# Weight-transpose pipeline cut into eight-tile double-buffered turns, with an early Sigmoid on the scalar engine

A Trainium2 kernel in raw Bass, reviewed for correctness before it was run.

## The reference

~~~python
import numpy as np
import jax
import jax.numpy as jnp
def _softmax(x, axis=-1):
    return jax.nn.softmax(x, axis=axis)
def _gelu(x):
    return jax.nn.gelu(x, approximate=True)
def _silu(x):
    return jax.nn.silu(x)
def _sigmoid(x):
    return jax.nn.sigmoid(x)
def _layernorm(x, axis=-1, eps=1e-05):
    m = jnp.mean(x, axis=axis, keepdims=True)
    v = jnp.var(x, axis=axis, keepdims=True)
    return (x - m) / jnp.sqrt(v + eps)
def _scatter_add(tgt, idx, src, axis=0):
    return tgt.at[idx].add(src)
def _segment_sum(src, seg, n):
    return jax.ops.segment_sum(src, seg, n)
kernel_name = 'mk_rec_standalone_d1_rec_r8_160355'
def setup_inputs(seed: int=0):
    np.random.seed(seed)
    _w = jnp.asarray
    def _rec_inputs():
        import jax
        import jax.numpy as jnp
        _rk = jax.random.key(seed)
        r_x = jax.random.bernoulli(jax.random.fold_in(_rk, 1), 0.0009984, (512, 10202)).astype(jnp.float32)
        return r_x
    r_x = _rec_inputs()
    def _L0_rec_setup():
        import jax, jax.numpy as jnp
        import numpy as np
        VOCAB = 10202
        DIM = 32
        BATCH = 512
        key = jax.random.key(seed)
        k1, k2 = jax.random.split(key)
        x = (jax.random.uniform(k1, (BATCH, VOCAB), dtype=jnp.float32) < 0.001).astype(jnp.float32)
        w = jax.random.normal(k2, (VOCAB, DIM), dtype=jnp.float32) * 0.05
        b = jnp.zeros((DIM,), dtype=jnp.float32)
        return {'x': x, 'w': w, 'b': b}
    _L0_rec_all = _L0_rec_setup()
    _L0_rec_in = {k: v for k, v in _L0_rec_all.items() if k in ('w', 'b')}
    del _L0_rec_all
    return {'r_x': r_x, 'L0_rec_w': _L0_rec_in['w'], 'L0_rec_b': _L0_rec_in['b']}
def reference(r_x, L0_rec_w, L0_rec_b):
    import jax
    import jax.numpy as jnp
    def _L0_rec_ref(x, w, b):
        import jax, jax.numpy as jnp
        import numpy as np
        VOCAB = 10202
        DIM = 32
        BATCH = 512
        h = jax.nn.sigmoid(x @ w + b)
        y_pred = jax.nn.sigmoid(h @ w.T)
        return y_pred
    y = _L0_rec_ref(r_x, L0_rec_w, L0_rec_b)
    return y
_drawn_inputs = setup_inputs
def setup_inputs(seed=0):
    import zlib
    import numpy as np
    out = dict(_drawn_inputs(seed))
    spreads = {'L0_rec_b': (0.0, 2.0)}
    factors = {'r_x': 8.0}
    for name, (base, spread) in spreads.items():
        noise = np.random.default_rng([zlib.crc32(name.encode()), seed]).standard_normal(out[name].shape)
        drawn = base * np.exp(spread * noise) if base else spread * noise
        out[name] = jnp.asarray(drawn.astype(out[name].dtype))
    for name, factor in factors.items():
        out[name] = (out[name] * factor).astype(out[name].dtype)
    return out
~~~

## The kernel before

This version passed the check below.

~~~python
from contextlib import ExitStack
import concourse.bass as bass
from concourse import mybir
P = 128
GROUPS = 4
D = 32
PARTS = 3
BATCH, VOCAB = 512, 10202
HALVES = 2
HB = BATCH // HALVES
TILES = -(-VOCAB // P)
FULL = TILES - 1
TAIL = VOCAB - FULL * P
CHUNK = 8
CHUNKS = TILES // CHUNK
BANK = 512
PAIR = 2
PAIR_BUFFERS = 2
ROUND = 2 * PAIR * BANK
ROUNDS = -(-VOCAB // ROUND)
PAIRS = ROUND // (PAIR * BANK)
TURN = ROUND // P
BTILES = HB // P
SLOTS = BTILES * ROUNDS
SPLIT_STEPS = 4
assert CHUNKS * CHUNK == TILES == ROUNDS * TURN
F32 = mybir.dt.float32
BF16 = mybir.dt.bfloat16
ALU = mybir.AluOpType
ACT = mybir.ActivationFunctionType
def autoencoder(nc, x_main, x_tail, w_main, w_tail, bias, y):
    with ExitStack() as ctx:
        def sb(name, shape, dt=F32):
            return ctx.enter_context(nc.sbuf_tensor(name, shape, dt))
        def psum(name, shape):
            return ctx.enter_context(nc.psum_tensor(name, shape, F32))
        def sem(name):
            return ctx.enter_context(nc.semaphore(name))
        x_sb = sb("x_sb", [P, CHUNKS, CHUNK * HB])
        y_sb = sb("y_sb", [P, SLOTS, ROUND])
        w_sb = sb("w_sb", [P, TILES * D])
        w_rest = sb("w_rest", [P, TURN, D])
        w_parts = sb("w_parts", [P, TURN, PARTS * D], BF16)
        wT_parts = sb("wT_parts", [PARTS * D, TILES * P], BF16)
        partial_sb = sb("partial_sb", [P, HB])
        h_sb = sb("h_sb", [PARTS * D, HB])
        h_rest = sb("h_rest", [PARTS * D, HB])
        h_parts = sb("h_parts", [PARTS * D, PARTS, HB], BF16)
        bias_sb = sb("bias_sb", [PARTS * D, 1])
        ident = sb("ident", [P, P], BF16)
        join = sb("join", [P, PARTS * D])
        logits_ps = psum("logits_ps", [P, PAIR_BUFFERS, PAIR, BANK])
        turned_ps = psum("turned_ps", [P, PAIR * BANK])
        partial_ps = psum("partial_ps", [P, BANK])
        total_ps = psum("total_ps", [P, BANK])
        w_loaded = sem("w_loaded")
        w_tail_loaded = sem("w_tail_loaded")
        w_tail_cleared = sem("w_tail_cleared")
        bias_loaded = sem("bias_loaded")
        x_loaded = [sem(f"x_loaded{c}") for c in range(CHUNKS)]
        masks_cleared = sem("masks_cleared")
        masks_step = sem("masks_step")
        w_split = sem("w_split")
        w_parts_free = sem("w_parts_free")
        turned_free = sem("turned_free")
        x_free = sem("x_free")
        partial_copied = sem("partial_copied")
        total_ready = sem("total_ready")
        h_ready = sem("h_ready")
        h_split = sem("h_split")
        logits_ready = sem("logits_ready")
        logits_free = sem("logits_free")
        y_stored = [sem(f"y_stored{q}") for q in range(ROUNDS)]
        MASK_STEPS = 1 + GROUPS
        X_DMAS = [1] * (CHUNKS - 1) + [2]
        block = ctx.enter_context(nc.Block())
        @block.sync
        def _(sp):
            sp.dma_start(w_sb[:, 0:FULL * D], w_main[:, :]).then_inc(w_loaded, 16)
            sp.sem_inc(x_free, CHUNKS)
            with sp.Fori(0, HALVES) as half:
                for c in range(CHUNKS):
                    sp.wait_ge(x_free, half * CHUNKS + (c + 1))
                    first, last = c * CHUNK, min((c + 1) * CHUNK, FULL)
                    sp.dma_start(x_sb[:, c, 0:(last - first) * HB],
                                 x_main[half, :, first * HB:last * HB]).then_inc(x_loaded[c], 16)
                sp.dma_start(x_sb[0:TAIL, CHUNKS - 1, (CHUNK - 1) * HB:CHUNK * HB],
                             x_tail[half, :, :]).then_inc(x_loaded[CHUNKS - 1], 16)
            for half in range(HALVES):
                with sp.Fori(0, BTILES) as btile:
                    for q in range(ROUNDS):
                        width = min(ROUND, VOCAB - q * ROUND)
                        sp.wait_ge(logits_free, PAIR_BUFFERS + half * SLOTS * PAIRS
                                   + btile * (ROUNDS * PAIRS) + (q + 1) * PAIRS)
                        sp.dma_start(y[half, btile, :, q * ROUND:q * ROUND + width],
                                     y_sb[:, btile * ROUNDS + q, 0:width]).then_inc(y_stored[q], 16)
            for q in range(ROUNDS):
                sp.wait_ge(y_stored[q], 16 * HALVES * BTILES)
        @block.gpsimd
        def _(pool):
            pool.memset(w_sb[:, FULL * D:TILES * D], 0.0).then_inc(w_tail_cleared, 1)
            pool.memset(ident[:, :], 0.0).then_inc(masks_cleared, 1)
            pool.memset(join[:, :], 0.0).then_inc(masks_cleared, 1)
            pool.wait_ge(masks_cleared, 2)
            pool.affine_select(out=ident[:, :], in_=ident[:, :], compare_op=ALU.not_equal, fill=1.0,
                               base=0, pattern=[[-1, P]], channel_multiplier=1).then_inc(masks_step, 1)
            join_v = join[:, :].rearrange("p (g d) -> p g d", g=PARTS)
            for g in range(GROUPS):
                pool.wait_ge(masks_step, g + 1)
                pool.affine_select(out=join_v, in_=join_v, compare_op=ALU.not_equal, fill=1.0,
                                   base=-g * D, pattern=[[0, PARTS], [-1, D]],
                                   channel_multiplier=1).then_inc(masks_step, 1)
        @block.tensor
        def _(pe):
            pe.sem_inc(w_parts_free, 1)
            turned = turned_ps[0:PARTS * D, :].bitcast(BF16)
            pe.wait_ge(masks_step, MASK_STEPS)
            with pe.Fori(0, ROUNDS) as n:
                pe.wait_ge(w_split, n * SPLIT_STEPS + SPLIT_STEPS)
                pe.wait_ge(turned_free, n + 1)
                for i in range(TURN):
                    last = nc.tensor.transpose(turned[:, i * P:(i + 1) * P], w_parts[:, i, :], ident[:, :])
                last.then_inc(w_parts_free, 1)
            with pe.Fori(0, HALVES) as half:
                for c in range(CHUNKS):
                    pe.wait_ge(x_loaded[c], (half + 1) * (16 * X_DMAS[c]))
                    for i in range(CHUNK):
                        t = c * CHUNK + i
                        g, rows = t % GROUPS, P if t < FULL else TAIL
                        last = nc.tensor.matmul(partial_ps[g * D:(g + 1) * D, 0:HB],
                                                w_sb[0:rows, t * D:(t + 1) * D],
                                                x_sb[0:rows, c, i * HB:(i + 1) * HB],
                                                start=t < GROUPS, stop=t >= TILES - GROUPS)
                    last.then_inc(x_free, 1)
                pe.wait_ge(partial_copied, half + 1)
                nc.tensor.matmul(total_ps[0:PARTS * D, 0:HB], join[:, :], partial_sb[:, :],
                                 start=True, stop=True).then_inc(total_ready, 1)
                pe.wait_ge(turned_free, ROUNDS + 1)
                with pe.Fori(0, BTILES) as btile:
                    pe.wait_ge(h_split, half * SPLIT_STEPS + SPLIT_STEPS)
                    for q in range(ROUNDS):
                        for pair in range(PAIRS):
                            pe.wait_ge(logits_free, half * (SLOTS * PAIRS) + btile * (ROUNDS * PAIRS)
                                       + (q * PAIRS + pair + 1))
                            for i in range(PAIR):
                                v = q * ROUND + (pair * PAIR + i) * BANK
                                for part in range(PARTS):
                                    last = nc.tensor.matmul(
                                        logits_ps[:, pair % PAIR_BUFFERS, i, :],
                                        h_parts[:, part, bass.ts(btile, P)], wT_parts[:, v:v + BANK],
                                        start=part == 0, stop=part == PARTS - 1)
                            last.then_inc(logits_ready, 1)
        @block.vector
        def _(dve):
            def split(whole, rest, parts, done, before):
                nc.vector.tensor_copy(parts[0], whole).then_inc(done, 1)
                dve.wait_ge(done, before + 1)
                nc.vector.tensor_tensor(rest, whole, parts[0], ALU.subtract).then_inc(done, 1)
                dve.wait_ge(done, before + 2)
                nc.vector.tensor_copy(parts[1], rest).then_inc(done, 1)
                dve.wait_ge(done, before + 3)
                nc.vector.tensor_tensor(parts[2], rest, parts[1], ALU.subtract).then_inc(done, 1)
            dve.wait_ge(w_loaded, 16)
            dve.wait_ge(w_tail_loaded, 16)
            with dve.Fori(0, ROUNDS) as n:
                dve.wait_ge(w_parts_free, n + 1)
                split(w_sb[:, bass.ts(n, TURN * D)].rearrange("p (t d) -> p t d", d=D), w_rest[:, :, :],
                      [w_parts[:, :, s * D:(s + 1) * D] for s in range(PARTS)],
                      w_split, n * SPLIT_STEPS)
            with dve.Fori(0, HALVES) as half:
                dve.wait_ge(x_free, half * CHUNKS + 2 * CHUNKS)
                nc.vector.tensor_copy(partial_sb[:, :], partial_ps[:, 0:HB]).then_inc(partial_copied, 1)
                dve.wait_ge(h_ready, half + 1)
                split(h_sb[:, :], h_rest[:, :], [h_parts[:, s, :] for s in range(PARTS)],
                      h_split, half * SPLIT_STEPS)
        @block.scalar
        def _(act):
            act.wait_ge(w_tail_cleared, 1)
            act.dma_start(w_sb[0:TAIL, FULL * D:TILES * D], w_tail[:, :]).then_inc(w_tail_loaded, 16)
            for g in range(PARTS):
                act.dma_start(bias_sb[g * D:(g + 1) * D, :], bias[:, :]).then_inc(bias_loaded, 16)
            act.sem_inc(turned_free, 1)
            act.sem_inc(logits_free, PAIR_BUFFERS)
            turned = turned_ps[0:PARTS * D, :].bitcast(BF16)
            with act.Fori(0, ROUNDS) as n:
                act.wait_ge(w_parts_free, n + 2)
                nc.scalar.activation(wT_parts[:, bass.ts(n, ROUND)], turned,
                                     ACT.Copy).then_inc(turned_free, 1)
            act.wait_ge(bias_loaded, 16 * PARTS)
            for half in range(HALVES):
                act.wait_ge(total_ready, half + 1)
                nc.scalar.activation(h_sb[:, :], total_ps[0:PARTS * D, 0:HB], ACT.Sigmoid,
                                     bias=bias_sb[:, 0:1]).then_inc(h_ready, 1)
                with act.Fori(0, BTILES) as btile:
                    for q in range(ROUNDS):
                        if half > 0:
                            act.wait_ge(y_stored[q], 16 * half * BTILES)
                        for pair in range(PAIRS):
                            act.wait_ge(logits_ready, half * SLOTS * PAIRS + btile * (ROUNDS * PAIRS)
                                        + (q * PAIRS + pair + 1))
                            nc.scalar.activation(
                                y_sb[:, btile * ROUNDS + q, pair * PAIR * BANK:(pair + 1) * PAIR * BANK],
                                logits_ps[:, pair % PAIR_BUFFERS, :, :],
                                ACT.Sigmoid).then_inc(logits_free, 1)
def kernel(r_x, L0_rec_w, L0_rec_b):
    import numpy as np
    import concourse.bacc as bacc
    from concourse.bass_utils import run_bass_kernel_spmd
    x, w, b = (np.asarray(a) for a in (r_x, L0_rec_w, L0_rec_b))
    x_main = x[:, :FULL * P].reshape(HALVES, HB, FULL, P).transpose(0, 3, 2, 1)
    x_tail = x[:, FULL * P:].reshape(HALVES, HB, TAIL).transpose(0, 2, 1)
    w_main = w[:FULL * P].reshape(FULL, P, D).transpose(1, 0, 2)
    arrays = {
        "x_main": np.ascontiguousarray(x_main).reshape(HALVES, P, FULL * HB),
        "x_tail": np.ascontiguousarray(x_tail),
        "w_main": np.ascontiguousarray(w_main).reshape(P, FULL * D),
        "w_tail": np.ascontiguousarray(w[FULL * P:]),
        "bias": b.reshape(D, 1),
    }
    nc = bacc.Bacc("TRN2", target_bir_lowering=False, num_devices=1)
    ins = [nc.dram_tensor(name, a.shape, F32, kind="ExternalInput").ap() for name, a in arrays.items()]
    y = nc.dram_tensor("y", (HALVES, BTILES, P, VOCAB), F32, kind="ExternalOutput").ap()
    autoencoder(nc, *ins, y)
    r = run_bass_kernel_spmd(nc, [arrays], core_ids=[0])
    return r.results[0]["y"].reshape(BATCH, VOCAB)
~~~

## The change

The setup phase splits `w` into three bf16 parts, transposes them on the tensor engine and copies them out of PSUM. It used to run in five single-buffered rounds of sixteen tiles. It now runs in ten turns of eight tiles with two buffers for `w_parts`, `w_rest` and `turned_ps`, one PSUM bank per turn, so that the vector, tensor and scalar engines overlap. A one-column Sigmoid into the scratch tile `warm` is issued early on the scalar engine, so that the activation table load falls in the time spent waiting for weights.

~~~diff
--- before.py
+++ after.py
@@ -18,13 +18,15 @@
 PAIR_BUFFERS = 2
 ROUND = 2 * PAIR * BANK
 ROUNDS = -(-VOCAB // ROUND)
 PAIRS = ROUND // (PAIR * BANK)
-TURN = ROUND // P
+TURN = 8
+TURN_BUFFERS = 2
+TURNS = TILES // TURN
 BTILES = HB // P
 SLOTS = BTILES * ROUNDS
 SPLIT_STEPS = 4
-assert CHUNKS * CHUNK == TILES == ROUNDS * TURN
+assert CHUNKS * CHUNK == TILES == TURNS * TURN and TURNS % TURN_BUFFERS == 0
 F32 = mybir.dt.float32
 BF16 = mybir.dt.bfloat16
 ALU = mybir.AluOpType
 ACT = mybir.ActivationFunctionType
@@ -38,20 +40,21 @@
             return ctx.enter_context(nc.semaphore(name))
         x_sb = sb("x_sb", [P, CHUNKS, CHUNK * HB])
         y_sb = sb("y_sb", [P, SLOTS, ROUND])
         w_sb = sb("w_sb", [P, TILES * D])
-        w_rest = sb("w_rest", [P, TURN, D])
-        w_parts = sb("w_parts", [P, TURN, PARTS * D], BF16)
+        w_rest = sb("w_rest", [P, TURN_BUFFERS, TURN, D])
+        w_parts = sb("w_parts", [P, TURN_BUFFERS, TURN, PARTS * D], BF16)
         wT_parts = sb("wT_parts", [PARTS * D, TILES * P], BF16)
         partial_sb = sb("partial_sb", [P, HB])
         h_sb = sb("h_sb", [PARTS * D, HB])
         h_rest = sb("h_rest", [PARTS * D, HB])
         h_parts = sb("h_parts", [PARTS * D, PARTS, HB], BF16)
         bias_sb = sb("bias_sb", [PARTS * D, 1])
         ident = sb("ident", [P, P], BF16)
+        warm = sb("warm", [P, 1])
         join = sb("join", [P, PARTS * D])
         logits_ps = psum("logits_ps", [P, PAIR_BUFFERS, PAIR, BANK])
-        turned_ps = psum("turned_ps", [P, PAIR * BANK])
+        turned_ps = psum("turned_ps", [P, TURN_BUFFERS, BANK])
         partial_ps = psum("partial_ps", [P, BANK])
         total_ps = psum("total_ps", [P, BANK])
         w_loaded = sem("w_loaded")
         w_tail_loaded = sem("w_tail_loaded")
@@ -72,8 +75,10 @@
         logits_free = sem("logits_free")
         y_stored = [sem(f"y_stored{q}") for q in range(ROUNDS)]
         MASK_STEPS = 1 + GROUPS
         X_DMAS = [1] * (CHUNKS - 1) + [2]
+        def turned(buf):
+            return turned_ps[0:PARTS * D, buf, :].bitcast(BF16)
         block = ctx.enter_context(nc.Block())
         @block.sync
         def _(sp):
             sp.dma_start(w_sb[:, 0:FULL * D], w_main[:, :]).then_inc(w_loaded, 16)
@@ -111,17 +116,18 @@
                                    base=-g * D, pattern=[[0, PARTS], [-1, D]],
                                    channel_multiplier=1).then_inc(masks_step, 1)
         @block.tensor
         def _(pe):
-            pe.sem_inc(w_parts_free, 1)
-            turned = turned_ps[0:PARTS * D, :].bitcast(BF16)
+            pe.sem_inc(w_parts_free, TURN_BUFFERS)
             pe.wait_ge(masks_step, MASK_STEPS)
-            with pe.Fori(0, ROUNDS) as n:
-                pe.wait_ge(w_split, n * SPLIT_STEPS + SPLIT_STEPS)
-                pe.wait_ge(turned_free, n + 1)
-                for i in range(TURN):
-                    last = nc.tensor.transpose(turned[:, i * P:(i + 1) * P], w_parts[:, i, :], ident[:, :])
-                last.then_inc(w_parts_free, 1)
+            with pe.Fori(0, TURNS // TURN_BUFFERS) as n:
+                for buf in range(TURN_BUFFERS):
+                    pe.wait_ge(w_split, n * (TURN_BUFFERS * SPLIT_STEPS) + (buf + 1) * SPLIT_STEPS)
+                    pe.wait_ge(turned_free, n * TURN_BUFFERS + (buf + 1))
+                    for i in range(TURN):
+                        last = nc.tensor.transpose(turned(buf)[:, i * P:(i + 1) * P],
+                                                   w_parts[:, buf, i, :], ident[:, :])
+                    last.then_inc(w_parts_free, 1)
             with pe.Fori(0, HALVES) as half:
                 for c in range(CHUNKS):
                     pe.wait_ge(x_loaded[c], (half + 1) * (16 * X_DMAS[c]))
                     for i in range(CHUNK):
@@ -134,9 +140,9 @@
                     last.then_inc(x_free, 1)
                 pe.wait_ge(partial_copied, half + 1)
                 nc.tensor.matmul(total_ps[0:PARTS * D, 0:HB], join[:, :], partial_sb[:, :],
                                  start=True, stop=True).then_inc(total_ready, 1)
-                pe.wait_ge(turned_free, ROUNDS + 1)
+                pe.wait_ge(turned_free, TURN_BUFFERS + TURNS)
                 with pe.Fori(0, BTILES) as btile:
                     pe.wait_ge(h_split, half * SPLIT_STEPS + SPLIT_STEPS)
                     for q in range(ROUNDS):
                         for pair in range(PAIRS):
@@ -161,13 +167,15 @@
                 dve.wait_ge(done, before + 3)
                 nc.vector.tensor_tensor(parts[2], rest, parts[1], ALU.subtract).then_inc(done, 1)
             dve.wait_ge(w_loaded, 16)
             dve.wait_ge(w_tail_loaded, 16)
-            with dve.Fori(0, ROUNDS) as n:
-                dve.wait_ge(w_parts_free, n + 1)
-                split(w_sb[:, bass.ts(n, TURN * D)].rearrange("p (t d) -> p t d", d=D), w_rest[:, :, :],
-                      [w_parts[:, :, s * D:(s + 1) * D] for s in range(PARTS)],
-                      w_split, n * SPLIT_STEPS)
+            with dve.Fori(0, TURNS // TURN_BUFFERS) as n:
+                for buf in range(TURN_BUFFERS):
+                    dve.wait_ge(w_parts_free, n * TURN_BUFFERS + (buf + 1))
+                    split(w_sb[:, bass.ds(n * (TURN_BUFFERS * TURN * D) + buf * TURN * D, TURN * D)]
+                          .rearrange("p (t d) -> p t d", d=D), w_rest[:, buf, :, :],
+                          [w_parts[:, buf, :, s * D:(s + 1) * D] for s in range(PARTS)],
+                          w_split, n * (TURN_BUFFERS * SPLIT_STEPS) + buf * SPLIT_STEPS)
             with dve.Fori(0, HALVES) as half:
                 dve.wait_ge(x_free, half * CHUNKS + 2 * CHUNKS)
                 nc.vector.tensor_copy(partial_sb[:, :], partial_ps[:, 0:HB]).then_inc(partial_copied, 1)
                 dve.wait_ge(h_ready, half + 1)
@@ -178,15 +186,17 @@
             act.wait_ge(w_tail_cleared, 1)
             act.dma_start(w_sb[0:TAIL, FULL * D:TILES * D], w_tail[:, :]).then_inc(w_tail_loaded, 16)
             for g in range(PARTS):
                 act.dma_start(bias_sb[g * D:(g + 1) * D, :], bias[:, :]).then_inc(bias_loaded, 16)
-            act.sem_inc(turned_free, 1)
+            act.sem_inc(turned_free, TURN_BUFFERS)
             act.sem_inc(logits_free, PAIR_BUFFERS)
-            turned = turned_ps[0:PARTS * D, :].bitcast(BF16)
-            with act.Fori(0, ROUNDS) as n:
-                act.wait_ge(w_parts_free, n + 2)
-                nc.scalar.activation(wT_parts[:, bass.ts(n, ROUND)], turned,
-                                     ACT.Copy).then_inc(turned_free, 1)
+            nc.scalar.activation(warm[:, :], w_sb[:, FULL * D:FULL * D + 1], ACT.Sigmoid)
+            with act.Fori(0, TURNS // TURN_BUFFERS) as n:
+                for buf in range(TURN_BUFFERS):
+                    act.wait_ge(w_parts_free, n * TURN_BUFFERS + (TURN_BUFFERS + buf + 1))
+                    nc.scalar.activation(
+                        wT_parts[:, bass.ds(n * (TURN_BUFFERS * TURN * P) + buf * TURN * P, TURN * P)],
+                        turned(buf), ACT.Copy).then_inc(turned_free, 1)
             act.wait_ge(bias_loaded, 16 * PARTS)
             for half in range(HALVES):
                 act.wait_ge(total_ready, half + 1)
                 nc.scalar.activation(h_sb[:, :], total_ps[0:PARTS * D, 0:HB], ACT.Sigmoid,
~~~

## The check

The check is the build for the chip, then a run in the instruction-level simulator with its race detector on. The run must end, and the outputs must be finite and agree with the reference within bounds. The ways it can end:

A. it passes
B. a data race: two accesses to the same memory (SBUF, PSUM or DRAM) that nothing orders, a PSUM bank conflict among them
C. a semaphore race: a wait that different increments can meet, or an increment or clear that is not ordered with a wait and can change what the wait sees
D. deadlock or hang: instructions wait on each other for ever, whether the build finds the cycle, the simulator stops, or the run times out
E. NaN or inf turns up in an output or on the way
F. wrong values: finite, but they differ from the reference by more than the check allows
G. a read of memory that was never written or still holds another tile's data, or an access out of bounds
H. the build refuses the kernel: no space, an operand or instruction that the hardware rules do not allow, or a check of the builder such as low-precision accumulation
I. the chip stops the program with an error

## The review, before the run

**Scalar prologue: `warm`.** This is the only new access outside the turn pipeline, and it deserves the least trust. The order on ACT is:

- `act.wait_ge(w_tail_cleared, 1)`
- `act.dma_start(w_sb[0:TAIL, FULL * D:TILES * D], w_tail[:, :]).then_inc(w_tail_loaded, 16)`
- three bias DMAs and two `sem_inc`
- `nc.scalar.activation(warm[:, :], w_sb[:, FULL * D:FULL * D + 1], ACT.Sigmoid)`

With FULL = 79, D = 32 and TAIL = 90, the DMA writes partitions 0–89, columns 2528–2559. The activation reads partitions 0–127, column 2528, so they share 90 elements.

The wait on `w_tail_cleared` orders the Pool memset before both, so the column is initialised and finite. Nothing orders the DMA's write against the read. Issuing a DMA only starts it, and per the Trainium skill's "DMA: Bandwidth & Descriptors" only the full completion count shows that its data has landed. ACT never waits on `w_tail_loaded`; only DVE does (`dve.wait_ge(w_tail_loaded, 16)`). Program order on the issuing engine is therefore no protection.

The value of `warm` is never used, so outputs would not change. A race detector judges accesses, however, and this is an unordered read and write of the same SBUF bytes. Reading an element that no DMA is filling, or waiting on `w_tail_loaded`, would close it.

**Turn semaphores, with turn k = 2n + buf, k = 0..9.**
- `w_parts_free` starts at 2 and gains 1 per turn. DVE waits for k+1, so turn 2 needs 3, meaning the transposes of turn 0 are finished. ACT waits for k+3, which is the transposes of turn k. Safe.
- `turned_free` starts at 2. PE waits for k+1, so turn 2 follows ACT's copy of turn 0. The final wait `TURN_BUFFERS + TURNS` = 12 covers all ten copies before `wT_parts` is read. Safe.
- `w_split` gains 4 per turn. PE waits for 8n + 4(buf+1) = 4(k+1). The split's base is 8n + 4·buf = 4k. Safe.
- DVE may now start turn 1 before the last subtract of turn 0 has completed. Both increment `w_split` from the same in-order engine, and a wait for 5 needs both. Back-to-back ACT increments of `logits_free` already follow this pattern in the passing version.

**Reuse of `w_rest` and `w_parts`.** Turn k+2 reuses the buffer only after PE's turn k, which itself waited for all four split steps. The last subtract's read of `w_rest[buf]` is therefore ordered before the overwrite. Neighbouring turns use different buffers.

**PSUM.** `turned_ps` [P, 2, 512] fp32 gives each buffer its own 2 KiB bank. Eight transposes of 128 bf16 columns fill 1024 columns, exactly one bank. PE writing one buffer while ACT reads the other touches different banks. Banks total 4 + 2 + 1 + 1 = 8.

**SBUF.** `w_rest` and `w_parts` keep their old totals (2048 and 3072 bytes). The whole is about 205,000 bytes per partition, under 208 KiB; `warm` adds only a few bytes.

**Indices.** At n = 4, buf = 1, `w_sb` ends at 2048 + 256 + 256 = 2560, and `wT_parts` at 8192 + 1024 + 1024 = 10240. Both are exact. The asserts hold: 10·8 = 80 and 10 % 2 = 0. The dynamic slice followed by `rearrange` has the shape that the earlier `bass.ts` form had.

**Numerics and later phases.** The split, the transposes and both matmul layers compute the same values. The `x_free`, `logits_*` and `y_stored` counts are untouched.

The turn pipeline closes on every count. The early Sigmoid's read of the tail column does not.

Chances: A 7%, B 87%, C 2%, D 1%, E 0.5%, F 0.5%, G 0.5%, H 1%, I 0.5%.

Forecast: B.

## The result

The version failed with a data race.

~~~text
RaceCondition: Single-core race (core 0)
READ(w_sb) without proper synchronization with prior op WRITE(w_sb) that updates w_tail_loaded to 16, but this READ only waited on w_tail_loaded >= 0. The prior op is SDMA packets on HWDGE queue of Activation (qActDynamicHW) engines 0,1,2,3,4,5,6,7,8,9,10,11,12,13,14 (#0 on engine 0).
Prior Instruction I-726 : ACT DMACopy wait:S[w_tail_cleared]>=1 out=[dt.float32@w_sb_set+2528:[[2560, 90], [1, 32]]] in=[dt.float32@w_tail_set:[[32, 90], [1, 32]]] queue=qActDynamicHW mode=Copy oob_is_err=True cce_op=AluOpType.bypass single_packet=False ant_dge_precooked=True  update:S[w_tail_loaded]+=16
Current Instruction I-732 : ACT Activation out=[dt.float32@warm_set:[[1, 128], [1, 1]]] in=[dt.float32@w_sb_set+2528:[[2560, 128], [1, 1]], 0, 1, 0] func=ActivationFunctionType.Sigmoid 
~~~

## The repair

A later version passed the same check. Against the failing version:

~~~diff
--- before.py
+++ after.py
@@ -50,7 +50,7 @@
         h_parts = sb("h_parts", [PARTS * D, PARTS, HB], BF16)
         bias_sb = sb("bias_sb", [PARTS * D, 1])
         ident = sb("ident", [P, P], BF16)
-        warm = sb("warm", [P, 1])
+        warm = sb("warm", [PARTS * D, 1])
         join = sb("join", [P, PARTS * D])
         logits_ps = psum("logits_ps", [P, PAIR_BUFFERS, PAIR, BANK])
         turned_ps = psum("turned_ps", [P, TURN_BUFFERS, BANK])
@@ -189,14 +189,14 @@
                 act.dma_start(bias_sb[g * D:(g + 1) * D, :], bias[:, :]).then_inc(bias_loaded, 16)
             act.sem_inc(turned_free, TURN_BUFFERS)
             act.sem_inc(logits_free, PAIR_BUFFERS)
-            nc.scalar.activation(warm[:, :], w_sb[:, FULL * D:FULL * D + 1], ACT.Sigmoid)
+            act.wait_ge(bias_loaded, 16 * PARTS)
+            nc.scalar.activation(warm[:, :], bias_sb[:, :], ACT.Sigmoid)
             with act.Fori(0, TURNS // TURN_BUFFERS) as n:
                 for buf in range(TURN_BUFFERS):
                     act.wait_ge(w_parts_free, n * TURN_BUFFERS + (TURN_BUFFERS + buf + 1))
                     nc.scalar.activation(
                         wT_parts[:, bass.ds(n * (TURN_BUFFERS * TURN * P) + buf * TURN * P, TURN * P)],
                         turned(buf), ACT.Copy).then_inc(turned_free, 1)
-            act.wait_ge(bias_loaded, 16 * PARTS)
             for half in range(HALVES):
                 act.wait_ge(total_ready, half + 1)
                 nc.scalar.activation(h_sb[:, :], total_ps[0:PARTS * D, 0:HB], ACT.Sigmoid,
~~~

## Which parts matter

Each of these was run through the same check:

- only the part of the repair at lines 53 to 53 (from `warm = sb("warm", [P, 1])`) of the failing version: was refused by the build ("AssertionError: activation partition size mismatch: AP[0] has 96 partitions, AP[1] has 128 partitions /   line 233, in kernel: autoencoder(nc, *ins, y) /   line 184, in autoencoder: @block.scalar")
- only the part of the repair at lines 192 to 192 (from `nc.scalar.activation(warm[:, :], w_sb[:, FULL * D:FULL * D + 1], ACT.S`) of the failing version: was refused by the build ("AssertionError: activation partition size mismatch: AP[0] has 128 partitions, AP[1] has 96 partitions /   line 234, in kernel: autoencoder(nc, *ins, y) /   line 184, in autoencoder: @block.scalar")
- only the part of the repair at lines 199 to 199 (from `act.wait_ge(bias_loaded, 16 * PARTS)`) of the failing version: failed with a data race, as before
- the repair without its part at lines 53 to 53 (from `warm = sb("warm", [P, 1])`) of the failing version: was refused by the build ("AssertionError: activation partition size mismatch: AP[0] has 128 partitions, AP[1] has 96 partitions /   line 233, in kernel: autoencoder(nc, *ins, y) /   line 184, in autoencoder: @block.scalar")
- the repair without its part at lines 192 to 192 (from `nc.scalar.activation(warm[:, :], w_sb[:, FULL * D:FULL * D + 1], ACT.S`) of the failing version: was refused by the build ("AssertionError: activation partition size mismatch: AP[0] has 96 partitions, AP[1] has 128 partitions /   line 232, in kernel: autoencoder(nc, *ins, y) /   line 184, in autoencoder: @block.scalar")
- the repair without its part at lines 199 to 199 (from `act.wait_ge(bias_loaded, 16 * PARTS)`) of the failing version: passed the check

## Why

**The fault.** One added line on the scalar engine reads bytes that a DMA may still be writing:

`nc.scalar.activation(warm[:, :], w_sb[:, FULL * D:FULL * D + 1], ACT.Sigmoid)`

A few lines earlier the same engine issues the DMA that fills those bytes:

`act.dma_start(w_sb[0:TAIL, FULL * D:TILES * D], w_tail[:, :]).then_inc(w_tail_loaded, 16)`

With FULL = 79, D = 32 and TAIL = 10202 − 79·128 = 90, the DMA writes 90 partitions from column 2528, 32 elements each. The message shows this as `w_sb_set+2528:[[2560, 90], [1, 32]]`. The activation reads 128 partitions of column 2528, shown as `w_sb_set+2528:[[2560, 128], [1, 1]]`. They share 90 elements, on partitions 0–89. The other DMA into `w_sb` stops at column 2527 and plays no part.

**Order of events.**
1. Pool clears the tail columns and raises `w_tail_cleared`.
2. ACT waits for that, so the memset is ordered before both later accesses.
3. ACT issues the tail DMA, which runs on the DMA engines and raises `w_tail_loaded` to 16 when it lands.
4. ACT issues the three bias DMAs and two `sem_inc`, then the Sigmoid, with no wait in between.

The only wait on `w_tail_loaded` is on the vector engine: `dve.wait_ge(w_tail_loaded, 16)`. ACT has none, hence "this READ only waited on w_tail_loaded >= 0". Program order on the issuing engine does not order the transfer: by the Trainium skill's "DMA: Bandwidth & Descriptors", only the full completion count says that the data has landed.

**What removes it.** The part of the repair at line 192 is the cure. It makes the Sigmoid read `bias_sb[:, :]`, and puts `act.wait_ge(bias_loaded, 16 * PARTS)` in front. The three bias DMAs add 16 each, so 48 is reached only when all three have landed. The new read is fully ordered, and the unordered read of `w_sb` no longer exists. This cures the race and does not merely silence the check. Without the added wait the new read would, by the code, race with the bias DMAs in the same way (not run).

The change of `warm` to `[PARTS * D, 1]` only makes the shapes agree: `bias_sb` has 96 partitions and `warm` had 128. The build refuses either of these two parts without the other, so they must go together.

The removal of the later wait at line 199 has nothing to do with the fault. Alone it leaves the race; the repair without it passed. It drops a wait that the moved one makes redundant.

The turn pipeline, with its two buffers and new semaphore counts, is unchanged in the repaired version. That version passed, so nothing in it fails this check.

**Not settled.** A smaller cure may be to keep the read of `w_sb` and add `act.wait_ge(w_tail_loaded, 16)` before it (not run). No run shows whether the early Sigmoid saves any time.

## On a chip

The unordered read would be real on a chip, since "DMA: Bandwidth & Descriptors" gives only the full semaphore count as proof that a DMA has landed, and the Sigmoid could see zeros, weights or a mixture across partitions. By the code it would not change `y`, because nothing reads `warm`. Nothing was run on a chip.

## The review in hindsight

The review forecast B and named the line, the DMA and the missing wait that the tool then reported. The deciding step was to write out the ACT prologue in order and look for who waits on `w_tail_loaded`: "ACT never waits on `w_tail_loaded`; only DVE does". It also worked out the overlap as 90 elements of column 2528, which matches the two access patterns in the message.

Two separations kept the conclusion firm. It saw that the wait on `w_tail_cleared` orders the memset but not the DMA. It also saw that an unused result does not excuse the access, because the detector judges accesses and not values.

Its clearing of the turn pipeline was borne out, since the repaired version keeps that pipeline and passed. Of the two cures it suggested, neither is the one that was run: the repair moved the read to `bias_sb` behind that buffer's own completion wait.

## What to carry to other kernels

When a change adds a dummy or warm-up instruction, check its operands as strictly as those of real work: list every writer of the bytes it reads, and find on its own engine the wait or explicit drain that covers each one. A DMA issued earlier from the same engine is not ordered before that engine's next compute instruction by program order; the order can come from a wait for its full completion count, on that engine or on another whose later semaphore increment that engine waits for. A wait for an earlier memset of the same bytes does not cover a DMA issued after it, and a result that nobody uses does not satisfy a race detector.
